# A change to a kernel

A Trainium2 kernel in raw Bass. Each change is traced through the code before it is run; then its result is given, and at the end why.

## The inputs

From the reference program:

~~~python
kernel_name = 'mk_decoder_postln_d2_seqx_r4_600ef4'
~~~

The reference program's inputs, by name, type and shape:

~~~text
x: float32 [2, 1024, 256]
ctx_1024: float32 [2, 77, 256]
mask_Bx1xSxS2_ik0: int32 [2, 1, 1024, 77]
L0_attn_norm_w: float32 [4, 256]
L0_attn_norm_b: float32 [4, 256]
L0_attn_in_proj_w: float32 [4, 256, 1024]
L0_attn_conv_w: float32 [4, 512, 4]
L0_attn_conv_b: float32 [4, 512]
L0_attn_xproj_w: float32 [4, 512, 96]
L0_attn_dtproj_w: float32 [4, 64, 512]
L0_attn_dtproj_b: float32 [4, 512]
L0_attn_A_log: float32 [4, 512, 16]
L0_attn_skip_D: float32 [4, 512]
L0_attn_out_proj_w: float32 [4, 512, 256]
L0_attn_fn_w: float32 [256]
L0_attn_fn_b: float32 [256]
L0_xattn_Wq: float32 [256, 256]
L0_xattn_bq: float32 [256]
L0_xattn_Wk1: float32 [256, 256]
L0_xattn_bk1: float32 [256]
L0_xattn_Wk2: float32 [256, 256]
L0_xattn_bk2: float32 [256]
L0_xattn_Wv1: float32 [256, 256]
L0_xattn_bv1: float32 [256]
L0_xattn_Wv2: float32 [256, 256]
L0_xattn_bv2: float32 [256]
L0_xattn_Wo: float32 [256, 256]
L0_xattn_bo: float32 [256]
L0_xattn_g0: float32 [256]
L0_xattn_beta0: float32 [256]
L0_xattn_g1: float32 [256]
L0_xattn_beta1: float32 [256]
L0_ffn_ln1_scale: float32 [256]
L0_ffn_ln1_shift: float32 [256]
L0_ffn_wq: float32 [256, 256]
L0_ffn_wk: float32 [256, 256]
L0_ffn_wv: float32 [256, 256]
L0_ffn_wo: float32 [256, 256]
L0_ffn_bo: float32 [256]
L0_ffn_ln2_scale: float32 [256]
L0_ffn_ln2_shift: float32 [256]
L0_ffn_gate_w: float32 [256, 8]
L0_ffn_w1: float32 [8, 256, 512]
L0_ffn_w2: float32 [8, 256, 512]
L0_ffn_w3: float32 [8, 512, 256]
L1_attn_Wk: float32 [256, 256]
L1_attn_bk: float32 [256]
L1_attn_Wv: float32 [256, 1024]
L1_attn_bv: float32 [1024]
L1_attn_Wf: float32 [1024, 256]
L1_attn_bf: float32 [256]
L1_xattn_W_Q: float32 [256, 256]
L1_xattn_W_K: float32 [256, 256]
L1_xattn_W_V: float32 [256, 256]
L1_xattn_W_O: float32 [256, 256]
L1_ffn_w_in: float32 [1024, 256]
L1_ffn_w_out: float32 [256, 512]
L1_ffn_w1: float32 [1024, 256]
L1_ffn_w2: float32 [8, 256, 512]
L1_ffn_wg: float32 [2, 256]
L1_ffn_we: float32 [8, 256]
L1_ffn_gb: float32 [2]
L1_ffn_eb: float32 [8]
~~~

## The kernel

This version passes the check below. Parts that the changes do not touch are left out, as marked.

~~~python
from contextlib import ExitStack
import concourse.bass as bass
from concourse import mybir
F32 = mybir.dt.float32
BF16 = mybir.dt.bfloat16
I32 = mybir.dt.int32
FR = mybir.dt.float32r
ALU = mybir.AluOpType
ACT = mybir.ActivationFunctionType
AX_X = mybir.AxisListType.X
P = 128
D = 256
DC = D // P
B = 2
S = 1024
TOK = B * S
NT = TOK // P
BT = S // P
BANK = 512
# ... lines 20 to 22 left out
class Shared:
    def __init__(self, nc, ctx, ins, out):
        self.nc, self.ctx, self.ins, self.out = nc, ctx, ins, out
        self.arena = ctx.enter_context(nc.sbuf_tensor("base", [P, BASE], F32))
# ... lines 27 to 30 left out
        self.ident_bf = self.take(None, P // 2).bitcast(BF16)
# ... lines 32 to 36 left out
        self.const_ready = ctx.enter_context(nc.semaphore("const_ready"))
# ... lines 38 to 43 left out
    def take(self, pattern, count, **sizes):
        view = self.arena[:, self.top:self.top + count]
        assert view.shape[1] == count, (self.top, count)
        self.top += count
        return view.rearrange(pattern, **sizes) if pattern else view
# ... lines 49 to 55 left out
        for _ in range(2):
# ... lines 57 to 64 left out
    def sem(self, name):
        handle = self.nc.alloc_semaphore(name=f"phase{self.phase}_{name}")
        self.phase_sems.append(handle)
        return handle
# ... lines 69 to 75 left out
        eng.affine_select(out=sh.ident, in_=sh.ident, compare_op=ALU.not_equal, fill=1.0, base=0,
                          pattern=[[-1, P]], channel_multiplier=1).then_inc(sh.const_ready, 2)
        eng.affine_select(out=sh.ident_bf, in_=sh.ident_bf, compare_op=ALU.not_equal, fill=1.0, base=0,
                          pattern=[[-1, P]], channel_multiplier=1).then_inc(sh.const_ready, 2)
# ... lines 80 to 82 left out
        self.sh = sh
# ... lines 84 to 93 left out
    def aggregate(self, eng, rep=0):
# ... lines 95 to 101 left out
    def vector(self, eng, src, dst, rep=0, wait_std=True):
# ... lines 103 to 107 left out
    def normalize(self, eng, src, dst, rep=0):
# ... lines 109 to 115 left out
    def scalar(self, eng, rep=0):
# ... lines 117 to 124 left out
        self.sh = sh
        self.turned, self.taken = sh.sem("turned"), sh.sem("turn_taken")
# ... lines 127 to 139 left out
    def scalar(self, eng, dst, run, scale=None, bias=None):
# ... lines 141 to 158 left out
    eng.matmul(dst, a[0], b[0], start=first, stop=False)
    eng.matmul(dst, a[0], b[1], start=False, stop=False)
    return eng.matmul(dst, a[1], b[0], start=False, stop=last)
def mamba(sh):
    nc, ins, ps = sh.nc, sh.ins, sh.psum
    NB, E, NS, R, KC = 4, 512, 16, 64, 4
# ... lines 165 to 167 left out
    UNITS = NS * M
# ... lines 169 to 184 left out
    PAD = KC - 1
    u_in = sh.take("p (m s) -> p m s", M * (PAD + BANK), m=M)
    zeros = sh.take("p (m k) -> p m k", M * PAD, m=M)
    hT = sh.take("p (c s) -> p c s", DC * BANK, c=DC)
# ... lines 189 to 197 left out
    rest = sh.take(None, BANK)
# ... lines 199 to 222 left out
    taken = [sh.sem(f"mb_taken{r}") for r in range(2)]
# ... lines 224 to 227 left out
    exped, logged, soft = sh.sem("mb_exped"), sh.sem("mb_logged"), sh.sem("mb_soft")
# ... lines 229 to 236 left out
    TURN, UP, XP, DTP, ZP = 0, 2, 6, 7, 11
# ... lines 238 to 261 left out
        for dst, name in ((n_w, "norm_w"), (n_b, "norm_b")):
            eng.dma_start(dst, ins["L0_attn_" + name].rearrange("i (c p) -> p i c", p=P),
                          allow_slow_non_contiguous=True).then_inc(n_loaded, 16)
        def load(i):
            for dst, src in (
                (w_in, ins["L0_attn_in_proj_w"][i].rearrange("(c p) n -> p c n", p=P)),
                (w_x, ins["L0_attn_xproj_w"][i].rearrange("(m p) n -> p m n", p=P)),
                (w_dt[0:R, :], ins["L0_attn_dtproj_w"][i]),
                (cw, ins["L0_attn_conv_w"][i].rearrange("(m p) k -> p m k", p=P)),
                (cb, ins["L0_attn_conv_b"][i].rearrange("(m p) -> p m", p=P)),
                (dtb, ins["L0_attn_dtproj_b"][i].rearrange("(m p) -> p m", p=P)),
                (skip, ins["L0_attn_skip_D"][i].rearrange("(m p) -> p m", p=P)),
                (a_log, ins["L0_attn_A_log"][i].rearrange("(m p) n -> p m n", p=P)),
            ):
                eng.dma_start(dst, src, allow_slow_non_contiguous=True).then_inc(w_loaded, 16)
# ... lines 277 to 309 left out
        for part in range(3):
# ... lines 311 to 406 left out
        def rows(f, c):
            k = use(f, TURN + c)
            eng.wait_ge(front_done, k + 1)
            eng.activation(hT[:, c, :], bank(k), ACT.Identity, bias=n_b[:, f // 4, c:c + 1],
                           scale=n_w[:, f // 4, c:c + 1]).then_inc(taken[k % 2], 1)
# ... lines 412 to 735 left out
    sh.done = (x_done, 1)
    sh.top = mark
    return {"sync": sync, "pool": pool, "scalar": scalar, "vector": vector, "tensor": tensor}
def mamba_out(sh):
# ... lines 740 to 745 left out
    before = sh.done
    def sync(eng):
        eng.wait_ge(*before)
# ... lines 749 to 756 left out
    def vector(eng):
        eng.wait_ge(*before)
# ... lines 759 to 762 left out
        for n, (v, op) in enumerate(((fw.unsqueeze(1).to_broadcast(wide), ALU.mult),
                                     (fb.unsqueeze(1).to_broadcast(wide), ALU.add), (x0, ALU.add))):
# ... lines 765 to 769 left out
    sh.done = (nm.normed, run2 * NT + NT)
    sh.top = mark
    return {"sync": sync, "scalar": scalar, "vector": vector}
HEADS, DH = 16, 16
G = 4
NG = HEADS // G
GROUPS = B * NG
PARTS = 3
Q_PARTS = (0, 1, 2, 0, 1, 0)
K_PARTS = (0, 0, 0, 1, 1, 2)
STACK = DH * len(Q_PARTS)
UNITS = [(h, t, kc) for t in range(BT) for h in range(G) for kc in range(t // 4 + 1)]
class Masks:
# ... lines 783 to 809 stand in the diff
    mp = sh.take(None, BT * G * PARTS // 2).bitcast(BF16).rearrange("p (t h j) -> p t h j", t=BT, j=PARTS)
    mt = sh.take(None, S // 2).bitcast(BF16)
    ex = sh.take("p (r h s) -> p r h s", RE * 2 * BANK, r=RE, h=2)
    oa = sh.take("p (r s) -> p r s", 2 * BANK, r=2)
# ... lines 814 to 821 stand in the diff
        units2 = [(qc, [(2 * hp, kt), (2 * hp + 1, kt)], qc) for qc in range(2) for kt in range(4 * qc + 4)
                  for hp in range(2)]
    else:
        units2 = [(qc, [(h, kt), (h, kt + 1)], qc * G + h) for qc in range(2) for h in range(G)
# ... lines 826 to 896 stand in the diff
                    eng.wait_ge(s["av_done"], i * U2 + u - RE + 1)
                bank = B0 + 2 * (u % 2)
                widths = [span(qc, kt)[1] for _, kt in blocks]
                if widths[0] == widths[1]:
                    eng.activation(ex[:, u % RE, :, 0:widths[0]], ps[:, bank:bank + 2, 0:widths[0]], ACT.Exp,
                                   scale=scale).then_inc(s["exped"], 2)
                else:
                    for k, w in enumerate(widths):
                        eng.activation(ex[:, u % RE, k, 0:w], ps[:, bank + k, 0:w], ACT.Exp,
# ... lines 906 to 918 stand in the diff
                h, t, kc = UNITS[u]
                w = min((t + 1) * P - kc * BANK, BANK)
                eng.wait_ge(s["s_done"], i * U1 + u + 1)
                eng.tensor_reduce(mx[:, kc, t, h:h + 1], ps[:, A0 + u % 2, 0:w], AX_X, ALU.max)\
# ... lines 923 to 934 left out
        def output(i, o):
            n = i * OUTS + o
            eng.wait_ge(s["turned"], n + 1)
            heads = G if packed else 1
            src = ps[:, ACC + o % 2, 0:4 * OUTW].rearrange("p (t h n) -> p t h n", t=4, h=heads)
            eng.reciprocal(rc[:, o % 2, :, 0:heads], src[:, :, :, ONE]).then_inc(s["recip"], 1)
            eng.wait_ge(s["recip"], n + 1)
            qc, h = (o, 0) if packed else (o // G, o % G)
            dst = out_tok(i, qc, h, heads)
# ... lines 944 to 978 stand in the diff
        def turn_max(i):
            eng.wait_ge(s["max_done"], i * MAXES + 5)
            for c in range(2):
                for t in range(4):
# ... lines 983 to 1001 stand in the diff
                mm = eng.transpose(ps[:, ACC + o % 2, t * OUTW:(t + 1) * OUTW], oa[0:OUTW, o % 2, t * P:(t + 1) * P],
# ... lines 1003 to 1014 stand in the diff
                    eng.wait_ge(s["exped"], i * (2 * U2) + 2 * u - 2)
                hi = min((u + 1) * U1 // EARLY, U1) if more else 0
# ... lines 1017 to 1037 stand in the diff
                lo = hi
                if more and u == TURN:
                    turn_max(i + 1)
                for n in range(OUTS):
# ... lines 1042 to 1053 stand in the diff
    st = sh.take("p (r s) -> p r s", 2 * S, r=2)
    rest = sh.take("p (r s) -> p r s", 2 * S, r=2)
    SLOTS = 4
    part = [sh.take(None, SLOTS * S // 2).bitcast(BF16).rearrange("p (r s) -> p r s", r=SLOTS) for _ in range(PARTS)]
    s = {k: sh.sem(f"{name}_{k}") for k in ("projected", "taken", "part0", "rest", "part1", "part2")}
    sent = [sh.sem(f"{name}_sent{r}") for r in range(SLOTS)]
    N = len(tasks)
    def tensor(eng):
        for n, (side, m, b, w, bias) in enumerate(t for t in tasks if t[3] is not None):
            if n >= 4:
                eng.wait_ge(s["taken"], n - 3 + (N - n_proj))
            for c in range(2):
                for k in range(DC):
                    mm = eng.matmul(ps[:, 2 * (n % 4) + c, :], w[:, k, m * P:(m + 1) * P],
                                    hT[:, k, b * S + c * BANK:b * S + (c + 1) * BANK], start=k == 0, stop=k == DC - 1)
            mm.then_inc(s["projected"], 1)
    def scalar(eng):
        proj = 0
        for n, (side, m, b, w, bias) in enumerate(tasks):
            if n >= 2:
                eng.wait_ge(s["rest"], n - 1)
            if n >= SLOTS:
                eng.wait_ge(sent[n % SLOTS], (n // SLOTS) * 48)
            if w is not None:
                proj += 1
                eng.wait_ge(s["projected"], proj)
                src = ps[:, 2 * ((proj - 1) % 4):2 * ((proj - 1) % 4) + 2, :].rearrange("p c s -> p (c s)")
            else:
                src = hT[:, m, b * S:(b + 1) * S]
            if bias is None:
                eng.activation(st[:, n % 2, :], src, ACT.Copy).then_inc(s["taken"], 1)
            else:
                eng.activation(st[:, n % 2, :], src, ACT.Identity, bias=bias[:, m:m + 1]).then_inc(s["taken"], 1)
            eng.wait_ge(s["taken"], n + 1)
            eng.activation(part[0][:, n % SLOTS, :], st[:, n % 2, :], ACT.Copy).then_inc(s["part0"], 1)
    def vector(eng):
        for n in range(N):
# ... lines 1091 to 1093 left out
            if n >= SLOTS:
                eng.wait_ge(sent[n % SLOTS], (n // SLOTS) * 48)
            eng.tensor_tensor(rest[:, n % 2, :], st[:, n % 2, :], part[0][:, n % SLOTS, :], ALU.subtract)\
                .then_inc(s["rest"], 1)
            eng.wait_ge(s["rest"], n + 1)
            eng.tensor_copy(part[1][:, n % SLOTS, :], rest[:, n % 2, :]).then_inc(s["part1"], 1)
    def pool(eng):
        for n in range(N):
            eng.wait_ge(s["part1"], n + 1)
            if n >= SLOTS:
                eng.wait_ge(sent[n % SLOTS], (n // SLOTS) * 48)
            eng.tensor_tensor(part[2][:, n % SLOTS, :], rest[:, n % 2, :], part[1][:, n % SLOTS, :], ALU.subtract)\
                .then_inc(s["part2"], 1)
    def sync(eng):
        for n, (side, m, b, w, bias) in enumerate(tasks):
            eng.wait_ge(s["part2"], n + 1)
            for j in range(PARTS):
# ... lines 1111 to 1117 stand in the diff
    mark = sh.top
    hT = sh.take("p (c s) -> p c s", DC * TOK, c=DC)
    v_all = sh.take("p (i t n) -> p i t n", NT * D, i=GROUPS, t=BT)
    o_tok = sh.take("p (t i n) -> p t i n", NT * D, i=GROUPS, t=BT)
    xn = o_tok.rearrange("p t i n -> p (t i n)").rearrange("p (t d) -> p t d", t=NT)
    w_all = sh.take("p (k c n) -> p k c n", 4 * DC * D, k=4, c=DC)
    bo = sh.take(None, 2 * D)
    ls, lb = sh.take(None, DC), sh.take(None, DC)
    scratch = sh.nc.dram_tensor("f0_parts", [2, PARTS, GROUPS, G * DH, S], BF16, kind="Internal").ap()
    loaded, kept = sh.sem("f0_loaded"), sh.sem("f0_kept")
    v_done, v_kept = sh.sem("f0_v_done"), sh.sem("f0_v_kept")
# ... lines 1129 to 1143 stand in the diff
        for k, w in enumerate(("wq", "wk", "wv", "wo")):
            eng.dma_start(w_all[:, k], ins["L0_ffn_" + w].rearrange("(c p) n -> p c n", p=P)).then_inc(loaded, 16)
        for k in range(2):
            eng.dma_start(bo[0:1, k * D:(k + 1) * D], ins["L0_ffn_bo"].rearrange("(o d) -> o d", o=1)).then_inc(loaded, 16)
        eng.dma_start(ls, feature_columns(ins["L0_ffn_ln1_scale"]), allow_slow_non_contiguous=True).then_inc(loaded, 16)
        eng.dma_start(lb, feature_columns(ins["L0_ffn_ln1_shift"]), allow_slow_non_contiguous=True).then_inc(loaded, 16)
        wp["sync"](eng)
        def stacks_wait(eng):
            for slot in sent:
                eng.wait_ge(*slot)
        att["sync"](eng, scratch, stacks_wait, lambda eng: eng.wait_ge(v_kept, 8))
# ... lines 1155 to 1160 stand in the diff
        tn.scalar(eng, hT, trun, scale=ls, bias=lb)
        wp["scalar"](eng)
        att["scalar"](eng)
        tn.scalar(eng, hT, trun2)
    def vector(eng):
        eng.wait_ge(*before)
        nm.vector(eng, lambda t: sh.x[:, t, :], lambda t: xn[:, t, :], run)
        wp["vector"](eng)
        for j in range(8):
            eng.wait_ge(v_done, j + 1)
            dst = v_all[:, (j // 4) * NG:(j // 4 + 1) * NG, 2 * (j % 4):2 * (j % 4) + 2, :].rearrange("p g t n -> p t g n")
            src = ps[:, j, :].rearrange("p (t g n) -> p t g n", t=2, g=NG)
            for t in range(2):
                ins_ = eng.tensor_copy(dst[:, t], src[:, t])
            ins_.then_inc(v_kept, 1)
        att["vector"](eng)
# ... lines 1177 to 1182 left out
    def tensor(eng):
        eng.wait_ge(*before)
        tn.tensor(eng, lambda t, c: xn[:, t, c * P:(c + 1) * P], trun, lambda e, t: e.wait_ge(nm.normed, run * NT + t + 1))
        eng.wait_ge(loaded, 16 * 8)
        eng.wait_ge(tn.taken, 8 * trun + 8)
        wp["tensor"](eng)
        eng.wait_ge(wp_taken, len(tasks))
# ... lines 1190 to 1196 left out
        eng.wait_ge(*sh.masks.ready)
        att["tensor"](eng)
        eng.wait_ge(s["scaled"], 4 + 4 * OUTS * GROUPS)
# ... lines 1200 to 1202 left out
        eng.wait_ge(tn.taken, 8 * trun2 + 8)
# ... lines 1204 to 1211 left out
    sh.done = (x_done, NT // 2)
    sh.top = mark
    return {"sync": sync, "pool": pool, "scalar": scalar, "vector": vector, "tensor": tensor}
EXPERTS, HID = 8, 512
HC = HID // P
CH = TOK // BANK
# ... lines 1218 to 1246 left out
def experts(sh):
    ins, nm, tn, ps = sh.ins, sh.norm, sh.turn, sh.psum
    before = sh.done
# ... lines 1250 to 1252 left out
    hT = sh.take("p (c s) -> p c s", DC * TOK, c=DC)
# ... lines 1254 to 1279 left out
    def loop(eng, body):
        with eng.Fori(0, E2 - 1) as pair:
            for r in range(2):
                body(pair * 2 + r, r, True)
        body(EXPERTS - 2, 0, True)
        body(EXPERTS - 1, 1, False)
# ... lines 1286 to 1291 left out
        def load(e):
            w12_raw = w_raw[:, 0:2 * DC * HID].rearrange("p (w c n) -> p w c n", w=2, c=DC)
            w3_raw = w_raw[:, 2 * DC * HID:].rearrange("p (c n) -> p c n", c=HC)
            for k in range(2):
                eng.dma_start(w12_raw[:, k], ins[("L0_ffn_w1", "L0_ffn_w2")[k]][bass.ds(e, 1)]
                              .rearrange("o (c p) n -> p (o c) n", p=P)).then_inc(w_in, 16)
            eng.dma_start(w3_raw, ins["L0_ffn_w3"][bass.ds(e, 1)].rearrange("o (c p) n -> p (o c) n", p=P))\
                .then_inc(w_in, 16)
# ... lines 1300 to 1307 left out
        tn.scalar(eng, hT, trun, scale=ls, bias=lb)
# ... lines 1309 to 1326 left out
        def body(e, r, more):
            for c in range(CH):
                if c == 2 and more:
                    weights_low(e + 1, 1 - r)
                for m in range(HC):
                    hidden_low(e, c, m)
# ... lines 1333 to 1381 left out
        def body(e, r, more):
            for c in range(CH):
                product(e, c, 2)
                product(e, c, 3)
                if c == 1 and more:
                    weights_high(e + 1, 1 - r)
                if c + 1 < CH or more:
                    for m in range(2):
                        product(e + (c + 1) // CH, (c + 1) % CH, m)
                sh.wait_apart(eng, s["o_done"], e * CH + c + 1)
                eng.wait_ge(s["added"], e * NT + 4 * c + 4)
                for t in range(4):
                    n = 4 * c + t
                    eng.scalar_tensor_tensor(acc[:, n, :], ps[:, 4 + 2 * (c % 2) + t // 2, (t % 2) * D:(t % 2 + 1) * D],
                                             wt[:, n, bass.ds(e, 1)], acc[:, n, :], ALU.mult, ALU.add)\
                        .then_inc(s["added"], 1)
# ... lines 1398 to 1425 left out
        def body(e, r, more):
            for c in range(CH):
                ab(e, r, c, 2)
                ab(e, r, c, 3)
                if c + 1 < CH:
                    ab(e, r, c + 1, 0)
                    ab(e, r, c + 1, 1)
                elif more:
                    ab(e + 1, 1 - r, 0, 0)
                    ab(e + 1, 1 - r, 0, 1)
                eng.wait_ge(s["hid_low"], e * UNITS_E + 4 * c + 4 + RING)
                if c >= 2 or not isinstance(e, int) or e > 0:
                    eng.wait_ge(s["added"], e * NT + 4 * c - 4 + NT)
                for t in range(4):
                    for m in range(HC):
                        mm = product_of_parts(eng, ps[:, 4 + 2 * (c % 2) + t // 2, (t % 2) * D:(t % 2 + 1) * D],
                                              [v[:, c % 2, m, t * P:(t + 1) * P] for v in hid],
                                              [v[:, r, m, :] for v in w3], m == 0, m == HC - 1)
                mm.then_inc(s["o_done"], 1)
        loop(eng, body)
    sh.done = (nm.normed, run2 * NT + NT)
    sh.top = mark
    return {"sync": sync, "pool": pool, "scalar": scalar, "vector": vector, "tensor": tensor}
CK = 77
# ... lines 1450 to 1452 left out
        self.sh = sh
        self.raw = sh.take("p (b d) -> p b d", B * D, b=B)
        self.rows = sh.take("p (c s) -> p c s", DC * B * CK, c=DC)
        self.of_head = sh.take(None, self.HC8)
        self.s = {k: sh.sem("ctx_" + k) for k in ("loaded", "turned", "ready", "heads")}
        self.ready = (self.s["ready"], 1)
    def stage(self):
        s, sh = self.s, self.sh
# ... lines 1461 to 1484 left out
        self.before = sh.done
        sh.done = self.ready
        return {"sync": sync, "pool": pool, "tensor": tensor, "scalar": scalar}
def query_softmax_attention(sh):
    ins, nm, tn, ps, cx = sh.ins, sh.norm, sh.turn, sh.psum, sh.context
    before = sh.done
    mark = sh.top
    hT = sh.take("p (c s) -> p c s", DC * TOK, c=DC)
# ... lines 1493 to 1496 left out
    rows = {n: sh.take(None, D) for n in ("bq", "bv1", "bv2", "bo")}
# ... lines 1498 to 1501 left out
    KT = -(-KEYS // P)
# ... lines 1503 to 1507 left out
    ex = sh.take("p (r s) -> p r s", 3 * S, r=3)
# ... lines 1509 to 1517 left out
    SC, ACC = 0, 6
# ... lines 1519 to 1526 left out
        eng.affine_select(out=own, in_=own, compare_op=ALU.is_ge, fill=0.0, base=0,
                          pattern=[[P, KT], [-CK, H8], [0, DH]], channel_multiplier=1).then_inc(s["own"], 1)
        eng.wait_ge(s["own"], 2)
        eng.affine_select(out=own, in_=own, compare_op=ALU.is_ge, fill=0.0, base=CK - 1,
                          pattern=[[-P, KT], [CK, H8], [0, DH]], channel_multiplier=-1).then_inc(s["own"], 1)
# ... lines 1532 to 1535 left out
        for n, dst in rows.items():
            eng.dma_start(dst[0:1, :], ins["L0_xattn_" + n].rearrange("(o d) -> o d", o=1)).then_inc(s["loaded"], 16)
        for n, dst in cols.items():
            eng.dma_start(dst, feature_columns(ins["L0_xattn_" + n]), allow_slow_non_contiguous=True).then_inc(s["loaded"], 16)
        for n, dst in affine.items():
# ... lines 1541 to 1691 left out
        def products(u):
            b, m, j, t = UNITS_X[u]
            r = slice(0, rows_of(t))
            eng.wait_ge(s["exped"], u + 1)
            eng.wait_ge(s["v_scaled"], u + 1)
            if u and u % PER == 0:
                eng.wait_ge(s["summed"], u // PER)
            for c in range(2):
                mm = eng.matmul(ps[:, ACC + c, :], vs[r, u % 3, :], ex[r, u % 3, c * BANK:(c + 1) * BANK],
                                start=u % PER == 0, stop=u % PER == PER - 1)
            mm.then_inc(s["av_done"], 1)
# ... lines 1703 to 1724 left out
    sh.done = (nm.normed, runs[2] * NT + NT)
    sh.top = mark
    return {"sync": sync, "pool": pool, "scalar": scalar, "vector": vector, "tensor": tensor}
def masked_cross_attention(sh):
    ins, nm, tn, ps, cx = sh.ins, sh.norm, sh.turn, sh.psum, sh.context
    before = sh.done
    mark = sh.top
    hT = sh.take("p (c s) -> p c s", DC * TOK, c=DC)
# ... lines 1733 to 1739 left out
    VN = DH + 1
# ... lines 1741 to 1774 left out
        def exponentials(t, r):
            sh.wait_apart(eng, s["less"], t + 1)
            eng.activation(sc[:, r], sc[:, r], ACT.Exp).then_inc(s["exped"], 1)
        take_q(0, 0)
        exponentials(0, 0)
        def body(t, r, more):
            if more:
                take_q(t + 1, 1 - r)
            take_turned(t, 0)
            take_turned(t, 1)
            if more:
                exponentials(t + 1, 1 - r)
# ... lines 1787 to 1789 left out
    def vector(eng):
# ... lines 1791 to 1813 left out
            eng.tensor_reduce(mx[:, r], sc[:, r], AX_X, ALU.max).then_inc(s["masked"], 1)
            eng.wait_ge(s["masked"], t * 3 + 2)
            eng.tensor_scalar(mx[:, r], mx[:, r], BAR, None, ALU.max).then_inc(s["masked"], 1)
# ... lines 1817 to 1822 left out
        def body(t, r, more):
            if more:
                scores(t + 1, 1 - r)
            sh.wait_apart(eng, s["av_done"], t + 1)
            src = ps[:, 6, 0:HEADS * VN].rearrange("p (h n) -> p h n", h=HEADS)
            eng.tensor_scalar(rc[:, r], src[:, :, DH], 1e-30, None, ALU.max).then_inc(s["recip"], 1)
            eng.wait_ge(s["recip"], t * 2 + 1)
            eng.reciprocal(rc[:, r], rc[:, r]).then_inc(s["recip"], 1)
            eng.wait_ge(s["recip"], t * 2 + 2)
            eng.tensor_tensor(o[:, bass.ds(t, 1), :].rearrange("p o (h n) -> p (o h) n", h=HEADS), src[:, :, 0:DH],
                              rc[:, r].unsqueeze(2).to_broadcast([P, HEADS, DH]), ALU.mult).then_inc(s["scaled"], 1)
        tiles(eng, body)
        for j in range(NT // 2):
            eng.wait_ge(s["o_done"], j + 1)
            pair = sh.x[:, 2 * j:2 * j + 2, :]
# ... lines 1838 to 1840 left out
    def tensor(eng):
# ... lines 1842 to 1881 left out
        def products(t, b):
            for half in range(2):
                eng.wait_ge(s["taken"], t * 2 + half + 1)
                if half == 0:
                    eng.wait_ge(s["scaled"], t + 1)
                for h in range(8):
                    n = 8 * half + h
                    mm = eng.matmul(ps[:, 6, n * VN:(n + 1) * VN], pT[0:CK, half, h, :],
                                    v[0:CK, bass.ds(b, 1), n, :].rearrange("p o n -> p (o n)"), start=True, stop=True)
            mm.then_inc(s["av_done"], 1)
# ... lines 1892 to 1908 left out
        eng.wait_ge(s["scaled"], NT + 1)
        tn.tensor(eng, lambda t, c: o[:, t, c * P:(c + 1) * P], t2, lambda e, t: None)
        eng.wait_ge(tn.taken, 8 * t2 + 8)
# ... lines 1912 to 1917 left out
    sh.done = (nm.normed, run * NT + NT)
    sh.top = mark
    return {"sync": sync, "scalar": scalar, "vector": vector, "tensor": tensor}
def gelu_attention(sh):
    ins, nm, tn, ps = sh.ins, sh.norm, sh.turn, sh.psum
    before = sh.done
    mark = sh.top
    WIDE = ins["L1_attn_Wv"].shape[1]
    DV = WIDE // HEADS
    GW = G * DV
    FC = WIDE // P
    o_tok = sh.take("p (t i n) -> p t i n", NT * WIDE, i=GROUPS, t=BT)
    early = o_tok.rearrange("p t i n -> p (t i n)")
    hT = early[:, 0:DC * TOK].rearrange("p (c s) -> p c s", c=DC)
    at = DC * TOK
# ... lines 1933 to 1941 left out
    assert at + 4 * WIDE <= NT * WIDE
    inner = sh.top
    parts_scratch = sh.nc.dram_tensor("l1_parts", [2, PARTS, GROUPS, G * DH, S], BF16, kind="Internal").ap()
    v_scratch = sh.nc.dram_tensor("l1_v", [GROUPS, S, GW], F32, kind="Internal").ap()
    loaded, wf_in = sh.sem("l1_loaded"), sh.sem("l1_wf_in")
    v_done, v_kept = sh.sem("l1_v_done"), sh.sem("l1_v_kept")
    v_sent = [sh.sem(f"l1_v_sent{r}") for r in range(4)]
    o_turned, o_done, x_done, gelu_done = (sh.sem("l1_" + k) for k in ("o_turned", "o_done", "x_done", "gelu_done"))
# ... lines 1950 to 1964 stand in the diff
    oT = sh.take("p (r f s) -> p r f s", 2 * FC * P, r=2, f=FC)
    def sync(eng):
        eng.wait_ge(*before)
# ... lines 1968 to 1971 left out
        wp["sync"](eng)
        def stacks_wait(eng):
            for slot in sent:
                eng.wait_ge(*slot)
        def send_v(eng):
            for t in range(NT):
                eng.wait_ge(v_kept, 2 * t + 2)
                dst = v_scratch[t // BT * NG:(t // BT + 1) * NG, t % BT * P:(t % BT + 1) * P].rearrange("g p n -> p g n")
# ... lines 1980 to 1982 left out
        att["sync"](eng, parts_scratch, stacks_wait, send_v)
        eng.wait_ge(s["scaled"], 4 + 4 * OUTS * GROUPS)
        eng.dma_start(wf, ins["L1_attn_Wf"].rearrange("(c p) n -> p c n", p=P)).then_inc(wf_in, 16)
        eng.dma_start(bf[0:1, :], ins["L1_attn_bf"].rearrange("(o d) -> o d", o=1)).then_inc(wf_in, 16)
# ... lines 1987 to 1992 stand in the diff
        eng.wait_ge(loaded, 64)
        wp["scalar"](eng)
        att["scalar"](eng)
# ... lines 1996 to 2002 left out
    def vector(eng):
        wp["vector"](eng)
        for j in range(2 * NT):
# ... lines 2006 to 2009 left out
            cols = slice(half * BANK, (half + 1) * BANK)
            eng.tensor_tensor(v_out[:, t % 4, cols], ps[:, j % 8, :], bv[:, cols], ALU.add).then_inc(v_kept, 1)
        for sem in v_sent:
# ... lines 2013 to 2020 left out
    def tensor(eng):
        eng.wait_ge(*before)
        tn.tensor(eng, lambda t, c: sh.x[:, t, c * P:(c + 1) * P], trun, lambda e, t: None)
        eng.wait_ge(loaded, 64)
        eng.wait_ge(tn.taken, 8 * trun + 8)
        wp["tensor"](eng)
        eng.wait_ge(wp["taken"], len(tasks))
# ... lines 2028 to 2036 left out
        eng.wait_ge(*sh.masks.ready)
        att["tensor"](eng)
        eng.wait_ge(s["scaled"], 4 + 4 * OUTS * GROUPS)
        def turn(t):
            if t >= 2:
                eng.wait_ge(gelu_done, t - 1)
            for f in range(FC):
                src = o_tok[:, t % BT, (t // BT) * NG + f // 2, (f % 2) * P:(f % 2 + 1) * P]
# ... lines 2045 to 2058 left out
    sh.done = (nm.normed, run * NT + NT)
    sh.top = mark
    return {"sync": sync, "pool": pool, "scalar": scalar, "vector": vector, "tensor": tensor}
def routed_ffn(sh):
    ins, nm, tn, ps = sh.ins, sh.norm, sh.turn, sh.psum
    before = sh.done
# ... lines 2065 to 2067 left out
    hT = sh.take("p (c s) -> p c s", DC * TOK, c=DC)
# ... lines 2069 to 2080 left out
        at = c if i else 2 + c % 2
# ... lines 2082 to 2086 left out
    ex = sh.take("p (t e) -> p t e", NT * EXPERTS, t=NT)
# ... lines 2088 to 2101 left out
    def loop(eng, body):
        with eng.Fori(0, EXPERTS // 2 - 1) as pair:
            for r in range(2):
                body(pair * 2 + r, r)
        body(EXPERTS - 2, 0)
        body(EXPERTS - 1, 1)
# ... lines 2108 to 2225 left out
        def body(e, r):
            for c in range(CH):
                if c == 1 and not (isinstance(e, int) and e == EXPERTS - 1):
                    weights_high(e + 1, 1 - r)
                sh.wait_apart(eng, s["o_done"], (e + 1) * CH + c + 1)
                eng.wait_ge(s["added"], e * NT + 4 * c + 4)
                for t in range(4):
                    n = 4 * c + t
                    eng.scalar_tensor_tensor(sh.x[:, n, :], out(c, t), wt[:, n, bass.ds(e, 1)], sh.x[:, n, :],
                                             ALU.mult, ALU.add).then_inc(s["added"], 1)
# ... lines 2236 to 2250 left out
        def products(e, c, slot):
            if c >= 2 or not isinstance(e, int) or e >= 0:
                eng.wait_ge(s["added"], (e + 1) * NT + 4 * c - 4)
            for t in range(4):
                for m in range(HC):
                    rows = hid_at((c if e_is_shared(e) else CH + c) * HC + m)
                    mm = product_of_parts(eng, ps[:, 4 + 2 * (c % 2) + t // 2, (t % 2) * D:(t % 2 + 1) * D],
                                          [v[:, t * P:(t + 1) * P] for v in rows], [v[:, slot, m, :] for v in w3],
                                          m == 0, m == HC - 1)
            mm.then_inc(s["o_done"], 1)
# ... lines 2261 to 2281 left out
        def body(e, r):
            eng.wait_ge(s["w_low"], e + 2)
            for c in range(CH):
                products(e, c, 1 - r)
        loop(eng, body)
    sh.done = (nm.normed, run * NT + NT)
    sh.top = mark
# ... lines 2289 to 2293 left out
    sh.masks = Masks(sh)
    return {"pool": sh.masks.pool}
def context_rows(sh):
    sh.context = Context(sh)
# ... lines 2298 to 2303 left out
        rows = sh.out.rearrange("b (t p) d -> p (b t) d", p=P)
# ... lines 2305 to 2339 left out
        sh = Shared(nc, ctx, ins, out)
# ... lines 2341 to 2376 left out
~~~

## The check

Each version is built for the chip and then run in the instruction-level simulator with its race detector on. The run must end, and the outputs must be finite and agree with the reference within bounds. A version can fail by a data race, a semaphore race, a deadlock, NaN or inf, wrong values, a read of memory that it has not written, or a refusal by the build. The simulator fills memory that was never written with NaN and refuses most reads of bytes that still belong to an earlier tile.

## Change 1, to the kernel above

~~~diff
--- before.py
+++ after.py
@@ -783,27 +783,24 @@
     def __init__(self, sh):
         self.sh = sh
         self.mask_q = sh.take(None, P // 2).bitcast(BF16)
-        self.mask_k = sh.take(None, P // 2).bitcast(BF16)
         self.made = sh.sem("masks_made")
-        self.ready = (self.made, 4)
+        self.ready = (self.made, 2)
     def pool(self, eng):
         made = self.made
         eng.memset(self.mask_q, 0.0).then_inc(made, 1)
-        eng.memset(self.mask_k, 0.0).then_inc(made, 1)
-        eng.wait_ge(made, 2)
+        eng.wait_ge(made, 1)
         eng.affine_select(out=self.mask_q, in_=self.mask_q, compare_op=ALU.is_ge, fill=-1e30,
                           base=0, pattern=[[-1, P]], channel_multiplier=1).then_inc(made, 1)
-        eng.affine_select(out=self.mask_k, in_=self.mask_k, compare_op=ALU.is_ge, fill=-1e30,
-                          base=0, pattern=[[1, P]], channel_multiplier=-1).then_inc(made, 1)
-def causal_attention(sh, name, dv, scale, v_load, out_tok):
+def causal_attention(sh, name, dv, scale, v_load, out_tok, staged, sent):
     ps, nc = sh.psum, sh.nc
     packed = dv == DH
     VW = 32 if packed else 80
     ONE = DH if packed else dv
     OUTW = P if packed else VW
     RE = 4
-    qs = sh.take(None, 2 * G * S // 2).bitcast(BF16).rearrange("p (r h s) -> p r h s", r=2, h=G)
-    ks = sh.take(None, 2 * G * S // 2).bitcast(BF16).rearrange("p (r h s) -> p r h s", r=2, h=G)
+    SLOTS = 3
+    qs, ks = ([sh.take(None, G * S // 2).bitcast(BF16).rearrange("p (h s) -> p h s", h=G) for _ in range(SLOTS - 1)] + [late]
+              for late in (part.rearrange("p r s -> p (r s)").bitcast(BF16).rearrange("p (h s) -> p h s", h=G) for part in staged))
     v = sh.take("p (r t h n) -> p r t h n", 2 * BT * G * VW, r=2, t=BT, h=G)
     mx = sh.take("p (k t h) -> p k t h", 2 * BT * G, k=2, t=BT)
     mr = sh.take("p (k t h) -> p k t h", 2 * BT * G, k=2, t=BT)
@@ -814,8 +811,8 @@
     rc = sh.take("p (r t h) -> p r t h", 2 * 4 * G, r=2, t=4)
     s = {k: sh.sem(f"{name}_{k}") for k in (
         "init", "s_done", "max_taken", "max_done", "mt_done", "mt_taken", "rows_in",
-        "st_done", "exped", "av_done", "acc_taken", "turned", "recip", "scaled")}
-    stacked = [sh.sem(f"{name}_stacked{r}") for r in range(2)]
+        "st_done", "exped", "masked", "av_done", "acc_taken", "turned", "recip", "scaled")}
+    stacked = [sh.sem(f"{name}_stacked{r}") for r in range(SLOTS)]
     v_in = [sh.sem(f"{name}_v_in{r}") for r in range(2)]
     U1 = len(UNITS)
     if packed:
@@ -826,71 +823,78 @@
                   for kt in range(0, 4 * qc + 4, 2)]
     U2 = len(units2)
     OUTS = units2[-1][2] + 1
+    cut = [u for u in range(U2) if units2[u][1][0][1] >= 4 * units2[u][0]]
     last_of = {o: max(u for u in range(U2) if units2[u][2] == o) for o in range(OUTS)}
     A0, B0, ACC = 0, 2, 6
     STACK_DMAS = 12
     LAG = 2
     EARLY = U2 * 6 // 8
     TURN = min(EARLY + 1, U2 - 2)
-    assert last_of[OUTS - 1] + 4 >= EARLY
+    assert last_of[OUTS - 1] + 4 >= EARLY and U2 % 2 == 0
     MAXES = 5
     def span(qc, kt):
         first = max(kt * P - qc * BANK, 0)
         return first, BANK - first
     def sync(eng, scratch, stacks_wait, v_wait):
-        def load_stacks(i, r):
+        def load_stacks(i):
             for side, (dst, which) in enumerate(((qs, Q_PARTS), (ks, K_PARTS))):
                 for blk, part in enumerate(which):
-                    src = scratch[side, part, bass.ds(i, 1)].rearrange("o (h d) s -> d (o h) s", h=G)
-                    eng.dma_start(dst[blk * DH:(blk + 1) * DH, r], src).then_inc(stacked[r], 16)
-        def load(i, r):
-            load_stacks(i, r)
-            v_load(eng, i, v[:, r], v_in[r])
-        def rows(i, r):
+                    src = scratch[side, part, i].rearrange("(h d) s -> d h s", h=G)
+                    eng.dma_start(dst[i % SLOTS][blk * DH:(blk + 1) * DH], src).then_inc(stacked[i % SLOTS], 16)
+        def load_v(i):
+            v_load(eng, i, v[:, i % 2], v_in[i % 2])
+        def rows(i):
             eng.wait_ge(s["mt_taken"], i * 2 + 2)
             for h in range(G):
-                eng.dma_start(qs[STACK:STACK + PARTS, r, h, :], mt[PARTS * h:PARTS * (h + 1), :])\
+                eng.dma_start(qs[i % SLOTS][STACK:STACK + PARTS, h, :], mt[PARTS * h:PARTS * (h + 1), :])\
                     .then_inc(s["rows_in"], 16)
-        eng.wait_ge(s["init"], 4)
+        eng.wait_ge(s["init"], 5)
         stacks_wait(eng)
-        load_stacks(0, 0)
-        load_stacks(1, 1)
+        for i in range(SLOTS):
+            load_stacks(i)
         v_wait(eng)
-        v_load(eng, 0, v[:, 0], v_in[0])
-        v_load(eng, 1, v[:, 1], v_in[1])
-        rows(0, 0)
-        def body(i, r, more):
-            if more:
-                rows(i + 1, 1 - r)
-            if not isinstance(i, int):
+        load_v(0)
+        load_v(1)
+        rows(0)
+        for i in range(GROUPS):
+            if i + 1 < GROUPS:
+                rows(i + 1)
+            if i + 2 < GROUPS:
                 eng.wait_ge(s["av_done"], (i + 1) * U2)
-                load(i + 2, r)
-        loop(eng, body)
-    def loop(eng, body):
-        with eng.Fori(0, GROUPS // 2 - 1) as pair:
-            for r in range(2):
-                body(pair * 2 + r, r, True)
-        body(GROUPS - 2, 0, True)
-        body(GROUPS - 1, 1, False)
+                load_v(i + 2)
+            if i + SLOTS < GROUPS:
+                load_stacks(i + SLOTS)
     def pool(eng, start):
         for wait in start:
             eng.wait_ge(*wait)
-        eng.memset(ks[STACK:STACK + PARTS], -1.0).then_inc(s["init"], 1)
-        eng.wait_ge(s["init"], 1)
+        for n, k in enumerate(ks[:SLOTS - 1]):
+            eng.memset(k[STACK:STACK + PARTS], -1.0).then_inc(s["init"], 1)
+            eng.wait_ge(s["init"], n + 1)
         eng.memset(v, 0.0).then_inc(s["init"], 1)
-        eng.wait_ge(s["init"], 2)
+        eng.wait_ge(s["init"], 3)
         eng.memset(mp, 0.0).then_inc(s["init"], 1)
-        eng.wait_ge(s["init"], 3)
+        eng.wait_ge(s["init"], 4)
         eng.memset(v[:, :, :, :, ONE:ONE + 1], 1.0).then_inc(s["init"], 1)
+    def masks(eng):
+        for slot in sent:
+            eng.wait_ge(*slot)
+        eng.memset(ks[SLOTS - 1][STACK:STACK + PARTS], -1.0).then_inc(s["init"], 1)
+        eng.wait_ge(s["init"], 6)
+        for i in range(GROUPS):
+            for u in cut:
+                eng.wait_ge(s["exped"], i * (2 * U2) + 2 * u + 2)
+                corner = ex[:, u % RE, :, 0:P]
+                eng.affine_select(out=corner, in_=corner, compare_op=ALU.is_ge, fill=0.0, base=0,
+                                  pattern=[[0, 2], [1, P]], channel_multiplier=-1).then_inc(s["masked"], 1)
     def take_rows(eng, i):
         eng.wait_ge(s["mt_done"], i + 1)
-        if not isinstance(i, int) or i > 0:
+        if i:
             eng.wait_ge(s["rows_in"], i * (16 * G))
         for c in range(2):
             eng.activation(mt[0:12, c * BANK:(c + 1) * BANK], ps[0:12, A0 + c, :], ACT.Copy)\
                 .then_inc(s["mt_taken"], 1)
     def scalar(eng):
-        def exponentials(i, r, more):
+        def exponentials(i):
             for u, (qc, blocks, o) in enumerate(units2):
                 eng.wait_ge(s["st_done"], i * U2 + u + 1)
                 if u >= RE:
@@ -906,13 +910,14 @@
                                        scale=scale).then_inc(s["exped"], 1)
                 for done in [n for n in range(OUTS) if min(last_of[n] + LAG + 1, U2 - 1) == u]:
                     take_output(i, done)
-                if more and u == TURN + 1:
+                if i + 1 < GROUPS and u == TURN + 1:
                     take_rows(eng, i + 1)
         def take_output(i, o):
             eng.wait_ge(s["av_done"], i * U2 + last_of[o] + 1)
             eng.activation(oa[0:OUTW, o % 2, :], ps[0:OUTW, ACC + o % 2, :], ACT.Copy).then_inc(s["acc_taken"], 1)
         take_rows(eng, 0)
-        loop(eng, exponentials)
+        for i in range(GROUPS):
+            exponentials(i)
     def vector(eng):
         def maxima(i, lo, hi):
             for u in range(lo, hi):
@@ -944,35 +949,34 @@
             for t in range(4):
                 eng.tensor_tensor(dst(t), src[:, t, :, 0:dv], rc[:, o % 2, t, 0:heads].unsqueeze(2)
                                   .to_broadcast([P, heads, dv]), ALU.mult).then_inc(s["scaled"], 1)
-        eng.wait_ge(s["init"], 4)
+        eng.wait_ge(s["init"], 5)
         eng.memset(rc, 0.0).then_inc(s["scaled"], 4)
         maxima(0, 0, U1)
         max_parts(0)
-        def body(i, r, more):
+        for i in range(GROUPS):
             lo = 0
             for o in range(OUTS):
-                if more:
+                if i + 1 < GROUPS:
                     hi = min((last_of[o] + LAG + 3) * U1 // EARLY, U1)
                     maxima(i + 1, lo, hi)
                     if lo < U1 and hi == U1:
                         max_parts(i + 1)
                     lo = hi
                 output(i, o)
-        loop(eng, body)
     def tensor(eng):
-        def score(i, r, u):
+        def score(i, u):
             h, t, kc = UNITS[u]
             w = min((t + 1) * P - kc * BANK, BANK)
             diagonal = kc == t // 4
             bank = A0 + u % 2
             if u == 0:
-                eng.wait_ge(stacked[r], (i - r) * (8 * STACK_DMAS) + 16 * STACK_DMAS)
-                if not isinstance(i, int) or i > 0:
+                eng.wait_ge(stacked[i % SLOTS], (i // SLOTS + 1) * (16 * STACK_DMAS))
+                if i:
                     eng.wait_ge(s["mt_taken"], i * 2)
             if u >= 2:
                 eng.wait_ge(s["max_taken"], i * U1 + u - 1)
-            mm = eng.matmul(ps[:, bank, 0:w], qs[0:STACK, r, h, t * P:(t + 1) * P],
-                            ks[0:STACK, r, h, kc * BANK:kc * BANK + w], start=True, stop=not diagonal)
+            mm = eng.matmul(ps[:, bank, 0:w], qs[i % SLOTS][0:STACK, h, t * P:(t + 1) * P],
+                            ks[i % SLOTS][0:STACK, h, kc * BANK:kc * BANK + w], start=True, stop=not diagonal)
             if diagonal:
                 mm = eng.matmul(ps[:, bank, w - P:w], sh.ident_bf, sh.masks.mask_q, start=False, stop=True)
             mm.then_inc(s["s_done"], 1)
@@ -983,19 +987,26 @@
                     mm = eng.matmul(ps[0:12, A0 + c, t * P:(t + 1) * P], mp[:, 4 * c + t].rearrange("p h j -> p (h j)"), sh.ident_bf,
                                     start=True, stop=True)
             mm.then_inc(s["mt_done"], 1)
-        def products(i, r, u, between):
-            qc, blocks, o = units2[u]
-            eng.wait_ge(s["exped"], i * (2 * U2) + 2 * u + 2)
-            if u == 0 or units2[u - 1][2] != o:
+        def products(i, u, between):
+            first_unit = u - 1 if packed else u
+            qc, _, o = units2[u]
+            if u in cut:
+                eng.wait_ge(s["masked"], i * len(cut) + cut.index(u) + 1)
+            else:
+                eng.wait_ge(s["exped"], i * (2 * U2) + 2 * u + 2)
+            if first_unit == 0 or units2[first_unit - 1][2] != o:
                 eng.wait_ge(s["scaled"], 4 + i * (4 * OUTS) + 4 * max(o - 1, 0))
-            for k, (h, kt) in enumerate(blocks):
-                first, w = span(qc, kt)
-                rows = slice(32 * h, 32 * h + 32) if packed else slice(0, VW)
-                mm = eng.matmul(ps[rows, ACC + o % 2, first:BANK], v[:, r, kt, h, :], ex[:, u % RE, k, 0:w],
-                                start=kt == 0, stop=kt == 4 * qc + 3)
-                if k == 0 and between:
-                    between(2)
-            mm.then_inc(s["av_done"], 1)
+            for n in range(first_unit, u + 1):
+                for k, (h, kt) in enumerate(units2[n][1]):
+                    first, w = span(qc, kt)
+                    rows = slice(32 * h, 32 * h + 32) if packed else slice(0, VW)
+                    mm = eng.matmul(ps[rows, ACC + o % 2, first:BANK], v[:, i % 2, kt, h, :], ex[:, n % RE, k, 0:w],
+                                    start=kt == 0, stop=kt == 4 * qc + 3)
+                    if k == 0 and between and not packed:
+                        between(2)
+            mm.then_inc(s["av_done"], u - first_unit + 1)
+            if between and packed:
+                between(2)
         def turn_output(i, o):
             eng.wait_ge(s["acc_taken"], i * OUTS + o + 1)
             for t in range(4):
@@ -1003,12 +1014,14 @@
                                    sh.ident[0:OUTW, 0:OUTW])
             mm.then_inc(s["turned"], 1)
         for u in range(U1):
-            score(0, 0, u)
+            score(0, u)
         turn_max(0)
-        def body(i, r, more):
+        for i in range(GROUPS):
+            more = i + 1 < GROUPS
             lo = 0
             eng.wait_ge(s["rows_in"], (i + 1) * (16 * G))
-            eng.wait_ge(v_in[r], (i - r) * (v_load.count // 2) + v_load.count)
+            eng.wait_ge(s["init"], 6)
+            eng.wait_ge(v_in[i % 2], (i // 2 + 1) * v_load.count)
             for u, (qc, blocks, o) in enumerate(units2):
                 bank = B0 + 2 * (u % 2)
                 if u >= 2:
@@ -1017,21 +1030,18 @@
                 cuts = [lo + (hi - lo) * q // 4 for q in range(5)] if more else [0] * 5
                 def between(q):
                     for n in range(cuts[q], cuts[q + 1]):
-                        score(i + 1, 1 - r, n)
+                        score(i + 1, n)
                 for k, (h, kt) in enumerate(blocks):
                     first, w = span(qc, kt)
-                    diagonal = kt >= 4 * qc
-                    mm = eng.matmul(ps[:, bank + k, 0:w], ks[0:STACK + PARTS, r, h, kt * P:(kt + 1) * P],
-                                    qs[0:STACK + PARTS, r, h, qc * BANK + first:(qc + 1) * BANK],
-                                    start=True, stop=not diagonal)
-                    if diagonal:
-                        mm = eng.matmul(ps[:, bank + k, 0:P], sh.ident_bf, sh.masks.mask_k, start=False, stop=True)
+                    mm = eng.matmul(ps[:, bank + k, 0:w], ks[i % SLOTS][0:STACK + PARTS, h, kt * P:(kt + 1) * P],
+                                    qs[i % SLOTS][0:STACK + PARTS, h, qc * BANK + first:(qc + 1) * BANK],
+                                    start=True, stop=True)
                     if k == 0:
                         between(0)
                 mm.then_inc(s["st_done"], 1)
                 between(1)
-                if u >= LAG:
-                    products(i, r, u - LAG, between)
+                if u >= LAG and (not packed or u % 2):
+                    products(i, u - LAG, between)
                 else:
                     between(2)
                 between(3)
@@ -1042,12 +1052,12 @@
                     if last_of[n] + LAG + 2 == u:
                         turn_output(i, n)
             for u in range(U2 - LAG, U2):
-                products(i, r, u, None)
+                if not packed or u % 2:
+                    products(i, u, None)
             for n in range(OUTS):
                 if last_of[n] + LAG + 2 > U2 - 1:
                     turn_output(i, n)
-        loop(eng, body)
-    ns = {"sync": sync, "pool": pool, "scalar": scalar, "vector": vector, "tensor": tensor}
+    ns = {"sync": sync, "pool": pool, "masks": masks, "scalar": scalar, "vector": vector, "tensor": tensor}
     return s, OUTS, ns
 def write_parts(sh, name, tasks, scratch, weights, hT, start):
     ps = sh.psum
@@ -1111,7 +1121,7 @@
                 dst = scratch[side, j, b * NG + 2 * m:b * NG + 2 * m + 2].rearrange("g r s -> (g r) s")
                 eng.dma_start(dst, part[j][:, n % SLOTS, :]).then_inc(sent[n % SLOTS], 16)
     n_proj = sum(t[3] is not None for t in tasks)
-    return [(sem, 48 * (N // SLOTS)) for sem in sent], {"taken": s["taken"], "sync": sync, "scalar": scalar, "vector": vector, "pool": pool, "tensor": tensor}
+    return (st, rest), [(sem, 48 * (N // SLOTS)) for sem in sent], {"taken": s["taken"], "sync": sync, "scalar": scalar, "vector": vector, "pool": pool, "tensor": tensor}
 def self_attention(sh):
     ins, nm, tn, ps = sh.ins, sh.norm, sh.turn, sh.psum
     before = sh.done
@@ -1129,15 +1139,14 @@
     o_done, x_done = sh.sem("f0_o_done"), sh.sem("f0_x_done")
     run, trun, trun2 = nm.use(), tn.use(), tn.use()
     tasks = [(side, m, b, w_all[:, side], None) for b in range(B) for m in range(2) for side in range(2)]
-    sent, wp = write_parts(sh, "f0p", tasks, scratch, w_all, hT, before)
+    staged, sent, wp = write_parts(sh, "f0p", tasks, scratch, w_all, hT, before)
     def v_load(eng, i, dst, sem):
         for h in range(G):
-            eng.dma_start(dst[:, :, h, 0:DH], v_all[:, bass.ds(i, 1), :, h * DH:(h + 1) * DH]
-                          .rearrange("p o t n -> p (o t) n")).then_inc(sem, 16)
+            eng.dma_start(dst[:, :, h, 0:DH], v_all[:, i, :, h * DH:(h + 1) * DH]).then_inc(sem, 16)
     v_load.count = 16 * G
     def out_tok(i, qc, h, heads):
-        return lambda t: o_tok[:, qc * 4 + t, bass.ds(i, 1), :].rearrange("p o (h n) -> p (o h) n", h=heads)
-    s, OUTS, att = causal_attention(sh, "f0", DH, DH ** -0.5, v_load, out_tok)
+        return lambda t: o_tok[:, qc * 4 + t, i, :].rearrange("p (h n) -> p h n", h=heads)
+    s, OUTS, att = causal_attention(sh, "f0", DH, DH ** -0.5, v_load, out_tok, staged, sent)
     def sync(eng):
         eng.wait_ge(*before)
         eng.dma_start(sh.x_before, sh.x.rearrange("p t d -> p (t d)")).then_inc(kept, 16)
@@ -1155,6 +1164,7 @@
     def pool(eng):
         att["pool"](eng, [before, sh.masks.ready])
         wp["pool"](eng)
+        att["masks"](eng)
     def scalar(eng):
         nm.scalar(eng, run)
         eng.wait_ge(loaded, 16 * 8)
@@ -1950,15 +1960,15 @@
     run, trun = nm.use(), tn.use()
     tasks = [(0, m, b, None, None) for b in range(B) for m in range(2)] + \
             [(1, m, b, wk, bk) for b in range(B) for m in range(2)]
-    sent, wp = write_parts(sh, "l1p", tasks, parts_scratch, None, hT, before)
+    staged, sent, wp = write_parts(sh, "l1p", tasks, parts_scratch, None, hT, before)
     def v_load(eng, i, dst, sem):
         for h in range(G):
-            eng.dma_start(dst[:, :, h, 0:DV], v_scratch[bass.ds(i, 1), :, h * DV:(h + 1) * DV]
-                          .rearrange("o (t p) n -> p (o t) n", p=P)).then_inc(sem, 16)
+            eng.dma_start(dst[:, :, h, 0:DV], v_scratch[i, :, h * DV:(h + 1) * DV]
+                          .rearrange("(t p) n -> p t n", p=P)).then_inc(sem, 16)
     v_load.count = 16 * G
     def out_tok(i, qc, h, heads):
-        return lambda t: o_tok[:, qc * 4 + t, bass.ds(i, 1), h * DV:(h + 1) * DV]
-    s, OUTS, att = causal_attention(sh, "l1", DV, 1.0, v_load, out_tok)
+        return lambda t: o_tok[:, qc * 4 + t, i, h * DV:(h + 1) * DV].unsqueeze(1)
+    s, OUTS, att = causal_attention(sh, "l1", DV, 1.0, v_load, out_tok, staged, sent)
     sh.top = inner
     wf = sh.take("p (c n) -> p c n", FC * D, c=FC)
     bf = sh.take(None, D)
@@ -1987,6 +1997,7 @@
     def pool(eng):
         att["pool"](eng, [before, sh.masks.ready])
         wp["pool"](eng)
+        att["masks"](eng)
     def scalar(eng):
         tn.scalar(eng, hT, trun)
         eng.wait_ge(tn.taken, 8 * trun + 8)
~~~

### Trace

1. The hunks in order.
 - `Masks`: `mask_k` goes (64 floats), and `ready` becomes `(made, 2)`.
 - `causal_attention` head: `qs`, `ks` become lists of three bf16 [p, h, s] slots, the third laid over `staged`.
 - Semaphores: `masked` is new and `stacked` has three entries. `cut` lists the diagonal units.
 - `sync`: Python-unrolled, stacks in `i % 3`, v in `i % 2`, `init` waits 5.
 - `pool`: two ks memsets, then v, mp, ones.
 - New `masks`: a third memset, then `affine_select` on `ex` corners.
 - `scalar`, `vector`, `tensor`: unrolled. The packed `products` takes two units and increments `av_done` by 2. The `mask_k` matmul goes.
 - `write_parts` returns `(st, rest)`. Both attentions pass `staged, sent`, index with plain `i`, and call `att["masks"]`.

2. `mask_k` removal. `made` counts memset 1, then `wait_ge(made, 1)`, then affine 2, so `ready` at 2 means `mask_q` is finished. In the printed code, outside `Masks` itself, only the deleted matmul read `mask_k`. This closes.

3. Sizes and names. Old `qs`: 2·4·1024/2 = 4096 floats. New: two takes of 4·1024/2 = 2048, again 4096. `st` is 2·S = 2048 floats, which bitcast to 4096 bf16 = G·S, so "p (h s)" with h=4 fits exactly. `rest` matches. The arena shrinks by 64 floats. The inner `SLOTS = 3` belongs to `causal_attention`; `write_parts` keeps its own 4. The tuple return is unpacked at both call sites.

4. Can stack load 2 overwrite `st` or `rest` while they are still used? In `write_parts`, N=8 and each `sent` target is 48·2 = 96. Each send follows `eng.wait_ge(s["part2"], n + 1)`. `part2` follows `part1`, which follows `rest`, whose subtraction reads `st` and `part[0]`. Lines 1091 to 1093, where vector presumably waits for `part0`, are left out and unchanged. `stacks_wait` waits on all `sent` before `load_stacks(2)`, so the last readers (pool for `rest`, scalar and vector for `st`) have completed. The full count means landed data, as the Trainium skill's DMA page states. This closes.

5. The third memset, `ks[SLOTS - 1][STACK:STACK + PARTS]`, covers partitions 96 to 98. Pool first waits on every `sent`, hence after its own `rest` reads. Stack loads write partitions 0 to 95 (six blocks of 16), so they are disjoint. `init` counts ks0 1, ks1 2, v 3, mp 4, ones 5, late ks 6, each after a wait on its predecessor, or for the late one after `sent`. `sync` and `vector` need 5: v and mp ready. Score matmuls read only `0:STACK`. The first read of rows 96 to 98 is behind tensor's `eng.wait_ge(s["init"], 6)`. Loads never rewrite those ks rows, so -1 persists for groups 5 and beyond. This closes.

6. Stack slots by hand, GROUPS=8. Groups 0, 3, 6 use slot 0 with targets 192, 384, 576; 1, 4, 7 slot 1; 2, 5 slot 2. `load_stacks(3)` comes at i=0 after `av_done` ≥ 24. Products(0,23) follow every score and st matmul of group 0 on TensorE, where matmuls complete in program order, as the Trainium skill's TensorE page says. Middle: i=3 loads group 6 into slot 0 after 96. Last: i=4 loads group 7 after 120. At i=5 only v 7 is loaded. The guard `i + 2 < GROUPS` holds whenever `i + 3 < GROUPS`, so the wait is always present. `score(i + 1, 0)` waits on its own slot's full count, and the next load on that semaphore is issued only after an `av_done` count that TensorE reaches after that wait, so no later increment can meet it.

7. `rows(i+1)` writes `qs[(i+1)%3]` rows 96 to 98, last read in group i-2. At loop trip i, `sync` has already passed `av_done` ≥ i·24. The `rows_in` target (i+1)·64 cannot be topped up by `rows(i+1)`, because scalar's `take_rows(i+1)` first waits for that same value. For v, target (i//2+1)·64 equals the old expression, and the write of `v[:, i % 2]` follows `av_done`.

8. Does the corner select keep the right entries? `ex` is [key, query]. `pattern=[[0, 2], [1, P]]`, multiplier -1 keeps j - p ≥ 0, query ≥ key, as the deleted `mask_k` did. For kt ≥ 4qc, `first = kt*P - qc*BANK`, so columns 0:P are the diagonal block. Packed units share one kt. Unpacked units pair kt, kt+1 from even kt, and 4qc is even, so both are diagonal. The smallest width is 128 = P. Both halves were written. The select reads SBUF, legal for GpSimd, in place on each core's own partitions. Future scores now pass through Exp unmasked and can exceed the causal maximum. An Exp overflow would need a gap near 88; `fill=0.0` replaces the finite entries. The initial weights are not visible, but a value there does not reach the product.

9. Ring order. U2 is 8+16 = 24 in both forms, and `cut` holds 16 units. For unit 8n's neighbours in `cut`, pool waits `exped` 2u+2, which both the joint `+2` and the two `+1` increments reach. Products wait `masked` i·16+index+1. A packed pair u-1, u has the same kt, so both are cut or neither is, and the later select is waited for. Scalar refills slot u%4 after `av_done` ≥ i·24+u-3, which follows products and therefore the select. For u<4 of the next group there is no explicit wait, but `st_done` comes from matmuls behind products(i,23), which waited for the select of 23. B0 reuse at u<2 is covered by the same chain: `masked` of 23 implies `exped` of 23.

10. Packed deadlock question. Products run at tensor u=3,5,...,23 for units 1,3,...,21, and the tail runs only 23; all units are covered once. Exp 4 needs `av_done` 1, given at tensor u=3 after exp 0, 1. Exp 6 needs 3, given by products(3) at u=5, which needs exp 3. Exp 20 needs 17, given by products(17) at u=19, needing exp 17. No cycle. `take_output` 0 needs 8, given by products(7) at u=9, before scalar's u=10 stop. Output 1 needs 24, from the tail, needing select 23 after exp 23, already issued by scalar.

11. `between(2)` is called exactly once per u: on even u or u<2 by the else, otherwise inside products. Scores issued by u=11 number 12·48/18 = 32, equal to vector's `hi` for o=0, before `output(0)` waits `turned`, which tensor gives at u=11. Scores finish at u=17, `turn_max` runs at u=19, and `take_rows` follows at scalar u=20. This closes.

12. Accumulator starts. Packed `first_unit` is 0 at u=1 and 8 at u=9, where `units2[7]` has o=0, so the `scaled` wait is kept at both. `start=kt == 0` is per head, and each head owns a 32-partition quadrant; the Trainium skill's PSUM page clears bits per bank and quadrant, so heads do not disturb each other. Without `mask_k`, the st matmul has `start=True, stop=True`, complete alone.

13. Shapes. `scratch[side, part, i]` is [64, 1024] to [16, 4, 1024], matching dst. `v_all[:, i, :, ...]` is [128, 8, 16]. f0 `out_tok` is [128, 4, 16], and l1 with `unsqueeze(1)` is [128, 1, DV]. In l1, `wf` over the reused region waits for all of `scaled`, behind every select and product. The four extra semaphores depend on a pool whose count is not printed; nothing shown makes it overflow.

14. Weighing. No fault was found. The riskiest new access is the third ks/qs slot over `rest` and `st`, closed by `for slot in sent: eng.wait_ge(*slot)` on both Pool and sync and by tensor's `init` wait of 6. Next is the select in the ex ring, closed by the `masked` wait. The residual risk is in lines left out and in semaphore count. The forecast is a pass.

Verdict before the run: it passes the check (chance of passing: 86 in 100).

### Result

The version passed the check. It also gave the right result on a Trainium2 chip.

## Why change 1 passed

A near version failed with a data race:

~~~text
RaceCondition: Serialization hazard (Pool instruction with Q7 core 0 writing SBUF partitions 96-111 then Pool instruction with Q7 core 6 writing SBUF partitions 96-111): the earlier instruction is Pool instruction #1419 and engine Pool is only synchronized with Pool instructions through #1417 when the current instruction issues; two Q7 cores both reading, or both writing, the same 16 SBUF partitions at the same time can corrupt data and hang the Pool engine (seen on trn2 hardware). Make the Pool engine wait for the earlier instruction's completion before it issues the current one.
Earlier instruction:
[cut]
~~~

From that version to this one:

~~~diff
--- before.py
+++ after.py
@@ -868,9 +868,11 @@
         for wait in start:
             eng.wait_ge(*wait)
-        for k in ks[:SLOTS - 1]:
+        for n, k in enumerate(ks[:SLOTS - 1]):
             eng.memset(k[STACK:STACK + PARTS], -1.0).then_inc(s["init"], 1)
+            eng.wait_ge(s["init"], n + 1)
         eng.memset(v, 0.0).then_inc(s["init"], 1)
         eng.wait_ge(s["init"], 3)
         eng.memset(mp, 0.0).then_inc(s["init"], 1)
+        eng.wait_ge(s["init"], 4)
         eng.memset(v[:, :, :, :, ONE:ONE + 1], 1.0).then_inc(s["init"], 1)
     def masks(eng):
@@ -878,4 +880,5 @@
             eng.wait_ge(*slot)
         eng.memset(ks[SLOTS - 1][STACK:STACK + PARTS], -1.0).then_inc(s["init"], 1)
+        eng.wait_ge(s["init"], 6)
         for i in range(GROUPS):
             for u in cut:
~~~

The fragile place is the chain of Pool memsets and selects that start on different partitions. Cores are counted from an operand's start partition. `k[STACK:STACK + PARTS]` starts at 96, so core 0 writes there, while in a 128-partition memset such as `v` core 6 writes partitions 96-111. The message states the rule: two cores writing the same 16 partitions need the Pool engine to wait for the earlier instruction's completion.

The near version put no wait between the small `ks` memsets and `eng.memset(v, 0.0)`. The memset of the second `ks` slot followed directly by that of `v` is likely the named pair: core 0, then core 6, on 96-111. Here `eng.wait_ge(s["init"], n + 1)` inside the loop makes Pool wait for each `ks` memset before the next instruction.

The late memset in `masks` has the same shape. It is followed by `affine_select` on 128-partition corners of `ex`, and `eng.wait_ge(s["init"], 6)` separates them. It makes the order direct. The `exped` wait for group 0 also follows the late memset, through tensor's `eng.wait_ge(s["init"], 6)` and `st_done`. The added wait for 4 orders `mp` before the ones memset. The kernel before the change held its single `ks` memset with `eng.wait_ge(s["init"], 1)`.

The trace in hindsight. The forecast was right, but no step examined the risk that the near version exposes. Step 5 came nearest: it recited the counts "each after a wait on its predecessor", yet used them only to show that memory was ready and disjoint, not that differently started Pool operands put two cores on partitions 96-111. Step 9 holds, but its "For unit 8n's neighbours in `cut`" is loose. The packed cut units are 0 to 7 and 16 to 23; the unpacked ones are 0 to 7, 10, 11, 14, 15, 18, 19, 22 and 23. Both lists hold 16 units. Step 14 ranks the staged slot first and omits the Pool core overlap. Steps 4 and 13 lean on left-out lines (vector's wait, the semaphore pool); the pass settles both for the simulator.

To carry over. When a change adds or moves Pool memsets or selects whose operands start on different partitions, map cores from each operand's start and check that Pool waits for the earlier instruction's completion before one that puts another core on the same 16 partitions.
